# A change to a kernel

A Trainium2 kernel in Tile for eight cores. Each change is traced through the code before it is run; then its result is given, and at the end why.

## The inputs

From the reference program:

~~~python
kernel_name = 'mk_flamingo_gated_d1_seqx_r4_4de3cc'
~~~

The reference program's inputs, by name, type and shape, before any split over the cores:

~~~text
x: bfloat16 [16, 256, 512]
ctx_2048: bfloat16 [16, 256, 512]
g_xattn: bfloat16 [1]
g_ffn: bfloat16 [1]
L0_xattn_Wh: bfloat16 [4, 128, 128]
L0_xattn_wg_w: bfloat16 [512, 512]
L0_xattn_wo_w: bfloat16 [512, 512]
L0_xattn_gn_gamma: bfloat16 [512]
L0_xattn_gn_beta: bfloat16 [512]
L0_ffn_gate_w: bfloat16 [8, 512]
L0_ffn_expert_gate: bfloat16 [8, 352, 512]
L0_ffn_expert_up: bfloat16 [8, 352, 512]
L0_ffn_expert_down: bfloat16 [8, 512, 352]
L0_ffn_shared_gate: bfloat16 [704, 512]
L0_ffn_shared_up: bfloat16 [704, 512]
L0_ffn_shared_down: bfloat16 [512, 704]
~~~

## The kernel

This version passes the check below.

~~~python
import numpy as np
import concourse.bass as bass
from concourse import mybir
from concourse.libnrt import PhysicalAddress, get_dma_mask_from_physical, logical_to_physical_core_id
F32 = mybir.dt.float32
BF = mybir.dt.bfloat16
ACT = mybir.ActivationFunctionType
OP = mybir.AluOpType
X = mybir.AxisListType.X
GROUPS = [list(range(8))]
C = 112
ET = mybir.EngineType
def input_shard_spec():
    return {}
def _decay_table():
    H, S = 4, 256
    gam = 1.0 - 2.0 ** (-5.0 - np.arange(H, dtype=np.float64))
    idx = np.arange(S, dtype=np.float64)
    expo = idx[None, :] - idx[:, None]
    D = np.where(expo[None] <= 0, gam[:, None, None] ** np.minimum(expo, 0)[None], 0.0)
    D = D / np.sqrt(D.sum(axis=-1))[:, None, :] / np.sqrt(128.0)
    t = D.reshape(H, 8, 32, 2, 128).transpose(1, 4, 0, 3, 2)
    return np.ascontiguousarray(t.reshape(8, 128, H * 2 * 32)).astype(np.float32)
def _consts():
    c = np.zeros((128, 128 * 3 + C), np.float32)
    c[:, 0:128] = np.eye(128)
    c[:, 128:256] = np.triu(np.ones((128, 128)), 1)
    c[:, 256:384] = 1.0
    c[:, 384:] = np.arange(C)[None, :]
    return c
def kernel(tc, ins, outs):
    nc = tc.nc
    out = outs[0]
    x8 = ins["x"].rearrange("(r b) s d -> r (b s) d", r=8)
    xq = ins["x"].rearrange("(j b) (r s) d -> r b s j d", b=4, r=8)
    ctx = ins["ctx_2048"].rearrange("b s d -> (b s) d")
    eg = ins["L0_ffn_expert_gate"].rearrange("e i h -> (e i) h")
    eu = ins["L0_ffn_expert_up"].rearrange("e i h -> (e i) h")
    ed = ins["L0_ffn_expert_down"].rearrange("e h i -> (e h) i")
    table = nc.inline_tensor(_decay_table(), name="decay_table")
    consts_d = nc.inline_tensor(_consts(), name="small_consts")
    pid = nc.gpsimd.partition_id()
    with tc.sbuf_pool(name="cst", bufs=1) as cst, tc.sbuf_pool(name="wts", bufs=1) as wts, \
            tc.sbuf_pool(name="pha", bufs=1) as pa, tc.psum_pool(name="ps", bufs=2) as ps:
        cons = cst.tile([128, 384 + C], BF, name="cons")
        ident, tri, ones, iota = cons[:, 0:128], cons[:, 128:256], cons[:, 256:384], cons[:, 384:384 + C]
        g2b = cst.tile([128, 2], BF, name="g2b")
        tg = cst.tile([128, 2], F32, name="tg")
        gnv = cst.tile([8, 128], BF, name="gnv")
        gb = cst.tile([128, 8], F32, name="gb")
        gamf, betf = gb[:, 0:4], gb[:, 4:8]
        ones512 = cst.tile([128, 128], BF, name="ones512")
        nc.vector.memset(ones512[:], 1.0 / 512)
        mhalf = cst.tile([128, 4], F32, name="mhalf")
        gw = cst.tile([8, 512], BF, name="gw")
        gwT = cst.tile([128, 4, 8], BF, name="gwT")
        x1 = cst.tile([128, 4, 512], F32, name="x1")
        hT = cst.tile([128, 4, 512], BF, name="hT")
        wgT_a = wts.tile([128, 4, 8 * 352], BF, name="wge")
        wuT_a = wts.tile([128, 4, 8 * 352], BF, name="wue")
        wdT_a = wts.tile([128, 3, 8 * 512], BF, name="wde")
        wgT_e, wuT_e, wdT_e = ([w[:, :, e * n:(e + 1) * n] for e in range(8)] for w, n in ((wgT_a, 352), (wuT_a, 352), (wdT_a, 512)))
        wgT_s = wts.tile([128, 4, 704], BF, name="wgs")
        wuT_s = wts.tile([128, 4, 704], BF, name="wus")
        wdT_s = wts.tile([128, 6, 512], BF, name="wds")
        def mi(dt=F32, shape=(128, 512)):
            return ps.tile(list(shape), dt, name="mi", tag="mi", bufs=2)
        xs = pa.tile([128, 4, 512], BF, name="xs")
        Wh = pa.tile([128, 4, 128], BF, name="Wh")
        wg = pa.tile([128, 4, 512], BF, name="wg", tag="wg")
        wo = pa.tile([128, 4, 512], BF, name="wo")
        mask = pa.tile([128, 256], F32, name="mask")
        cN = pa.tile([128, 32, 512], BF, name="cN", tag="V")
        pct_cm = tc.sbuf_pool(name="pct", bufs=1)
        pct = pct_cm.__enter__()
        xb = pct.tile([128, 4, 512], BF, name="xb")
        cT = pct.tile([128, 4, 512], BF, name="cT")
        def load_cn(i0, i1):
            for i in range(i0, i1, 4):
                nc.sync.dma_start(out=cN[:, i:i + 4, :], in_=ctx[i * 128:(i + 4) * 128, :].rearrange("(j p) d -> p j d", p=128))
        nc.gpsimd.dma_start(out=cons[:], in_=consts_d[:, :])
        nc.sync.dma_start(out=Wh[:], in_=ins["L0_xattn_Wh"].rearrange("h d e -> d h e"))
        pid_sp = nc.sync.partition_id()
        for j in range(0, 4, 2):
            nc.sync.dma_start(out=xb[:, j:j + 2, :], in_=x8[bass.ds(pid_sp, 1), j * 128:(j + 2) * 128, :].rearrange("o (j p) d -> (o p) j d", p=128))
        nc.gpsimd.dma_start(out=mask[:], in_=table[bass.ds(pid, 1), :, :].rearrange("o p f -> (o p) f"))
        for b in range(4):
            nc.sync.dma_start(out=xs[b * 32:(b + 1) * 32, :, :], in_=xq[bass.ds(pid_sp, 1), b, :, :, :].rearrange("o s j d -> (o s) j d"))
        nc.sync.dma_start_transpose(out=cT[:], in_=ctx[bass.ds(pid_sp * 512, 512), :])
        nc.sync.dma_start(out=wg[:], in_=ins["L0_xattn_wg_w"].rearrange("(k p) j -> p k j", p=128))
        load_cn(0, 16)
        def load_ffn():
            nc.sync.dma_start_transpose(out=wgT_s[:], in_=ins["L0_ffn_shared_gate"][:, :])
            nc.sync.dma_start_transpose(out=wuT_s[:], in_=ins["L0_ffn_shared_up"][:, :])
            nc.sync.dma_start_transpose(out=wdT_s[:, 0:5, :], in_=ins["L0_ffn_shared_down"][:, 0:640])
            nc.sync.dma_start_transpose(out=wdT_s[:, 5:6, :], in_=ins["L0_ffn_shared_down"][:, 576:704])
            for e in range(4):
                nc.sync.dma_start_transpose(out=wgT_a[:, :, e * 704:(e + 1) * 704], in_=eg[e * 704:(e + 1) * 704, :])
                nc.sync.dma_start_transpose(out=wuT_a[:, :, e * 704:(e + 1) * 704], in_=eu[e * 704:(e + 1) * 704, :])
                nc.sync.dma_start_transpose(out=wdT_a[:, 0:2, e * 1024:(e + 1) * 1024], in_=ed[e * 1024:(e + 1) * 1024, 0:256])
                nc.sync.dma_start_transpose(out=wdT_a[:, 2:3, e * 1024:(e + 1) * 1024], in_=ed[e * 1024:(e + 1) * 1024, 224:352])
        sched = tc.manual_schedule(engines={ET.PE, ET.DVE, ET.Activation, ET.Pool})
        sched.__enter__()
        warm = cst.tile([128, 1], F32, name="warm")
        nc.vector.memset(warm[:], 0.0)
        nc.scalar.activation(warm[:], warm[:], ACT.Silu)
        nc.scalar.dma_start(out=gnv[0:4, :], in_=ins["L0_xattn_gn_gamma"].rearrange("(k p) -> k p", p=128))
        nc.scalar.dma_start(out=gnv[4:8, :], in_=ins["L0_xattn_gn_beta"].rearrange("(k p) -> k p", p=128))
        nc.scalar.dma_start(out=gw[:], in_=ins["L0_ffn_gate_w"][:, :])
        nc.scalar.dma_start(out=g2b[:, 0:1], in_=ins["g_xattn"].rearrange("(o n) -> o n", o=1).to_broadcast([128, 1]))
        nc.scalar.dma_start(out=g2b[:, 1:2], in_=ins["g_ffn"].rearrange("(o n) -> o n", o=1).to_broadcast([128, 1]))
        nc.vector.memset(mhalf[:], -0.5)
        nc.vector.memset(ones512[:], 1.0 / 512)
        scx = pct.tile([128, 8, 8, 32], BF, name="scx")
        scr = pct.tile([128, 8, 256], BF, name="scr")
        AT = pa.tile([128, 8, 32], BF, name="AT")
        AT2 = AT[:].rearrange("p a s -> p (a s)")
        def scores(h):
            sc = ps.tile([128, 2, 256], F32, name="sc", tag="vg", bufs=3)
            for tt in range(2):
                for b in range(2):
                    nc.tensor.matmul(sc[:, tt, :], lhsT=cT[:, h, b * 256 + tt * 128:b * 256 + tt * 128 + 128], rhs=qT[:, h, b * 256:b * 256 + 256],
                                     start=(b == 0), stop=(b == 1))
            for tt in range(2):
                (nc.vector.tensor_copy if h % 2 else nc.scalar.copy)(scx[:, :, h * 2 + tt, :], sc[:, tt, :].rearrange("p (r s) -> p r s", r=8))
        xl = pa.tile([128, 4, 512], BF, name="xl", tag="xlw")
        xlT = pa.tile([128, 4, 512], BF, name="xlT", tag="xlT")
        xbl = pct.tile([128, 4, 512], BF, name="xbl")
        xbT = pct.tile([128, 4, 512], BF, name="xbT")
        st = pa.tile([128, 4, 6], F32, name="st", bufs=2)
        def norm_stats(src, n):
            mv = pa.tile([128, 4, 2], F32, name=f"mv{n}")
            rs = pa.tile([128, 4], F32, name=f"rs{n}")
            def stat(j):
                nc.vector.bn_stats(st[:, j, :], src[:, j, :])
                nc.vector.bn_aggr(mv[:, j, :], st[:, j, :])
                if j % 2:
                    js = slice(j - 1, j + 1)
                    nc.vector.tensor_scalar(rs[:, js], mv[:, js, 1], 1e-5, None, OP.add)
                    nc.gpsimd.tensor_tensor(rs[:, js], rs[:, js], mhalf[:, js], OP.pow)
            return mv, rs, stat
        def norm_apply(src, dst, mr):
            for j in range(4):
                nc.vector.tensor_scalar(dst[:, j, :], src[:, j, :], mr[0][:, j, 0:1], mr[1][:, j:j + 1], OP.subtract, OP.mult)
        def norm_transpose(src, dst, eng):
            for h in range(4):
                tp = mi(BF)
                for j in range(4):
                    nc.tensor.transpose(tp[:, j * 128:(j + 1) * 128], src[:, j, h * 128:(h + 1) * 128], ident)
                (nc.vector.tensor_copy if eng[h] else nc.scalar.copy)(dst[:, h, :], tp[:])
        whT = pa.tile([128, 4, 128], BF, name="whT")
        Mh = pa.tile([128, 4, 128], BF, name="Mh")
        qT = pa.tile([128, 4, 512], BF, name="qT", tag="qT")
        warm_src = pct.tile([128, 512], BF, name="warm_src")
        nc.vector.memset(warm_src[:], 0.0)
        def keep_warm(n):
            wp = ps.tile([128, 512], F32, name="wp", tag="y", bufs=1)
            for _ in range(n):
                nc.tensor.matmul(wp[:], lhsT=ones512[:], rhs=warm_src[:], start=True, stop=True)
        wsum = pa.tile([128, 4], F32, name="wsum")
        Wm = pa.tile([128, 4, 128], BF, name="Wm")
        nc.vector.reduce_sum(wsum[:], Wh[:], axis=X)
        for h in range(4):
            nc.vector.tensor_scalar(Wm[:, h, :], ones512[:], wsum[:, h:h + 1], None, OP.mult)
        keep_warm(5)
        tp = mi(BF)
        for h in range(4):
            nc.tensor.transpose(tp[:, h * 128:(h + 1) * 128], Wh[:, h, :], ident)
        nc.scalar.copy(whT[:].rearrange("p h e -> p (h e)"), tp[:])
        mp = mi()
        for h in range(4):
            nc.tensor.matmul(mp[:, h * 128:(h + 1) * 128], lhsT=whT[:, h, :], rhs=whT[:, h, :], start=True, stop=True)
        nc.scalar.copy(Mh[:].rearrange("p h e -> p (h e)"), mp[:])
        keep_warm(2)
        mvb, rsb, stat_b = norm_stats(xb, "b")
        for j in range(4):
            stat_b(j)
        norm_apply(xb, xbl, (mvb, rsb))
        nc.scalar.activation(tg[:], g2b[:], ACT.Tanh)
        tp = mi(BF, (128, 40))
        nc.tensor.transpose(tp[:, 0:8], gnv[:], cons[0:8, 0:8])
        for k in range(4):
            nc.tensor.transpose(tp[:, 8 + k * 8:16 + k * 8], gw[:, k * 128:(k + 1) * 128], cons[0:8, 0:8])
        nc.scalar.copy(gb[:], tp[:, 0:8])
        nc.scalar.copy(gwT[:].rearrange("p k e -> p (k e)"), tp[:, 8:40])
        keep_warm(5)
        ccs_cm = tc.collective(replica_groups=GROUPS, shared_outs=[scr[:]], sems=1)
        ccs = ccs_cm.__enter__()
        msum = pa.tile([128, 3, 4], F32, name="msum")
        mvs = pa.tile([128, 2, 2], F32, name="mvs")
        junk = pct.tile([128, 512], BF, name="junk", bufs=2)
        for j in (2, 3):
            nc.scalar.activation(junk[:], xs[:, j, :], ACT.Identity, accum_out=msum[:, 0, j:j + 1])
        nc.vector.tensor_scalar(msum[:, 0, 2:4], msum[:, 0, 2:4], -1.0 / 512, None, OP.mult)
        for j in (2, 3):
            nc.scalar.activation(junk[:], xs[:, j, :], ACT.Square, bias=msum[:, 0, j:j + 1], accum_out=msum[:, 1, j:j + 1])
        norm_transpose(xbl, xbT, (1, 1, 1, 1))
        keep_warm(1)
        for h in range(4):
            qp = mi()
            nc.tensor.matmul(qp[:], lhsT=Mh[:, h, :], rhs=xbT[:, h, :], start=True, stop=True)
            nc.scalar.copy(qT[:, h, :], qp[:])
            if h < 2:
                keep_warm(1)
        for j in range(2):
            nc.vector.bn_stats(st[:, j, :], xs[:, j, :])
            nc.vector.bn_aggr(mvs[:, j, :], st[:, j, :])
        nc.vector.tensor_scalar(msum[:, 0, 0:2], mvs[:, :, 0], -1.0, None, OP.mult)
        nc.vector.tensor_scalar(msum[:, 2, 0:2], mvs[:, :, 1], 1e-5, None, OP.add)
        nc.vector.tensor_scalar(msum[:, 2, 2:4], msum[:, 1, 2:4], 1.0 / 512, 1e-5, OP.mult, OP.add)
        nc.gpsimd.tensor_tensor(msum[:, 2, :], msum[:, 2, :], mhalf[:], OP.pow)
        def norm_seq(j):
            nc.vector.tensor_scalar(xl[:, j, :], xs[:, j, :], msum[:, 0, j:j + 1], msum[:, 2, j:j + 1], OP.add, OP.mult)
        scores(0)
        norm_seq(0)
        norm_seq(1)
        scores(1)
        norm_seq(2)
        keep_warm(1)
        scores(2)
        scores(3)
        norm_seq(3)
        keep_warm(3)
        inc = ccs.remote_dma_broadcast_einops(scr[:], scx[:].rearrange("p r a s -> p r (a s)"), remote_sem=ccs.sems[0], rearrange="R p S f -> S p R f")
        ccs.wait_inc(ccs.sems[0], inc, acquire=[scr[:]])
        ccs_cm.__exit__(None, None, None)
        nc.vector.memset(cN[:, 16:32, 0:1], 0.0)
        nc.vector.memset(wo[:, :, 0:1], 0.0)
        nc.sync.dma_start(out=wo[:], in_=ins["L0_xattn_wo_w"].rearrange("(k p) j -> p k j", p=128))
        load_cn(16, 32)
        load_ffn()
        norm_transpose(xl, xlT, (0, 1, 0, 1))
        wT = pa.tile([128, 4, 512], BF, name="wT", tag="xlw")
        bW = pa.tile([128, 4, 512], BF, name="bW")
        def gate_w(j):
            wp = mi()
            for k in range(4):
                nc.tensor.matmul(wp[:], lhsT=wg[:, k, j * 128:(j + 1) * 128], rhs=xlT[:, k, :], start=(k == 0), stop=(k == 3))
            wr = pa.tile([128, 512], BF, name="wr", bufs=2)
            nc.scalar.activation(wr[:], wp[:], ACT.Relu)
            return wr
        def gate_scale(j, wr):
            nc.vector.tensor_scalar(wT[:, j, :], wr[:], gamf[:, j:j + 1], None, OP.mult)
            nc.vector.tensor_scalar(bW[:, j, :], wr[:], betg[:, j:j + 1], None, OP.mult)
        betg = cst.tile([128, 4], F32, name="betg")
        nc.vector.tensor_scalar(betg[:], betf, tg[:, 0:1], None, OP.mult)
        for j in range(2):
            gate_scale(j, gate_w(j))
        sc = ps.tile([128, 256], F32, name="scs", tag="y", bufs=1)
        for r in range(8):
            nc.tensor.matmul(sc[:], lhsT=ident, rhs=scr[:, r, :], start=(r == 0), stop=(r == 7))
        am = pct.tile([128, 256], F32, name="am")
        am1 = pct.tile([128, 256], F32, name="am1")
        nc.vector.tensor_tensor(am[:], sc[:], mask[:], OP.mult)
        nc.vector.tensor_scalar(am1[:], am[:], 1.0, None, OP.max)
        nc.vector.scalar_tensor_tensor(AT2, am[:], -1.0, am1[:], OP.mult, OP.max)
        for j in range(2, 4):
            gate_scale(j, gate_w(j))
        def base_mm(j):
            bp = ps.tile([128, 512], F32, name="bp", tag="oa" if j % 2 else "y", bufs=1 + j % 2)
            for k in range(4):
                nc.tensor.matmul(bp[:], lhsT=bW[:, k, j * 128:(j + 1) * 128], rhs=wo[:, k, :], start=(k == 0), stop=False)
            nc.tensor.matmul(bp[:], lhsT=ident, rhs=xs[:, j, :], start=False, stop=True)
            return bp
        oso = [pa.tile([128, 2, 4, 256], BF, name="oso", tag="qT"), pa.tile([128, 2, 4, 256], BF, name="oso1")]
        us = {}
        def attend_u(hf):
            for hp in range(2):
                uT = ps.tile([128, 2, 256], F32, name="uT", tag="oa", bufs=2)
                for hi in range(2):
                    h = hp * 2 + hi
                    for b in range(8):
                        for tt in range(2):
                            nc.tensor.matmul(uT[:, hi, b * 32:(b + 1) * 32], lhsT=cN[:, (hf * 8 + b) * 2 + tt, h * 128:(h + 1) * 128],
                                             rhs=AT[:, h * 2 + tt, :], start=(tt == 0), stop=(tt == 1))
                u = pa.tile([128, 2, 256], BF, name="u", bufs=2)
                (nc.vector.tensor_copy if hp and not hf else nc.scalar.copy)(u[:], uT[:])
                us[hf, hp] = u
        def attend_o(hf):
            Os, Oq = oso[hf][:, 0, :, :], oso[hf][:, 1, :, :]
            oTs = []
            for hp in range(2):
                oT = ps.tile([128, 2, 256], F32, name="oT", tag="vg", bufs=3)
                for hi in range(2):
                    nc.tensor.matmul(oT[:, hi, :], lhsT=Wh[:, hp * 2 + hi, :], rhs=us[hf, hp][:, hi, :], start=True, stop=True)
                oTs.append(oT)
            mu = mi(F32, (128, 256))
            for h in range(4):
                nc.tensor.matmul(mu[:], lhsT=Wm[:, h, :], rhs=us[hf, h // 2][:, h % 2, :], start=(h == 0), stop=(h == 3))
            mus = pa.tile([128, 256], F32, name="mus")
            nc.scalar.copy(mus[:], mu[:])
            for hp in range(2):
                hs = slice(hp * 2, hp * 2 + 2)
                nc.vector.tensor_tensor(Os[:, hs, :], oTs[hp][:], mus[:].rearrange("p (o t) -> p o t", o=1).to_broadcast([128, 2, 256]), OP.subtract)
                nc.scalar.activation(Oq[:, hs, :], Os[:, hs, :], ACT.Square, scale=1.0 / 64.0)
        G2 = pa.tile([128, 2, 4, 256], BF, name="G2", tag="wg")
        def center_g(hf):
            cs = slice(hf * 256, hf * 256 + 256)
            for hp in range(2):
                hs = slice(hp * 2, hp * 2 + 2)
                nc.vector.tensor_tensor(G2[:, hf, hs, :], oso[hf][:, 0, hs, :], wT[:, hs, cs], OP.mult)
        gst = [pa.tile([128, 3, 2], F32, name=f"gst{i}") for i in range(2)]
        rs2 = [pa.tile([128, 2], F32, name=f"rs2{i}") for i in range(2)]
        st2 = [pa.tile([128, 2, 6], F32, name=f"st2{i}") for i in range(2)]
        mv2 = [pa.tile([128, 2, 2], F32, name=f"mv2{i}") for i in range(2)]
        def stats(hf):
            Oq = oso[hf][:, 1, :, :]
            sp = mi(F32, (128, 2))
            for j in range(2):
                for h in range(4):
                    nc.tensor.matmul(sp[:, j:j + 1], lhsT=Oq[:, h, j * 128:(j + 1) * 128], rhs=ones[:, 0:1],
                                     start=(h == 0), stop=(h == 3))
            g = gst[hf]
            nc.vector.tensor_scalar(g[:, 0, :], sp[:], 4096.0 / 512, 1e-3, OP.mult, OP.add)
            nc.gpsimd.tensor_tensor(g[:, 1, :], g[:, 0, :], mhalf[:, 0:2], OP.pow)
        def project(hf, j):
            p1 = mi() if hf else ps.tile([128, 512], F32, name="p1", tag="vg", bufs=3)
            for k in range(4):
                nc.tensor.matmul(p1[:], lhsT=G2[:, hf, k, j * 128:(j + 1) * 128], rhs=wo[:, k, :], start=(k == 0), stop=(k == 3))
            return p1
        def residual(hf, j, p1):
            jj = hf * 2 + j
            if j == 0:
                nc.vector.tensor_scalar(gst[hf][:, 2, :], gst[hf][:, 1, :], tg[:, 0:1], None, OP.mult)
            nc.vector.scalar_tensor_tensor(x1[:, jj, :], p1[:], gst[hf][:, 2, j:j + 1], base[jj], OP.mult, OP.add)
            nc.vector.bn_stats(st2[hf][:, j, :], x1[:, jj, :])
            nc.vector.bn_aggr(mv2[hf][:, j, :], st2[hf][:, j, :])
            nc.vector.tensor_scalar(rs2[hf][:, j:j + 1], mv2[hf][:, j, 1:2], 1e-5, None, OP.add)
            nc.gpsimd.tensor_tensor(rs2[hf][:, j:j + 1], rs2[hf][:, j:j + 1], mhalf[:, 0:1], OP.pow)
        base = [x1[:, j, :] for j in range(4)]
        def base_part(j):
            bp = base_mm(j)
            nc.scalar.copy(x1[:, j, :], bp[:])
        hh = pa.tile([128, 4, 512], BF, name="hh", tag="xlT")
        def norm2(hf, j):
            jj = hf * 2 + j
            nc.vector.tensor_scalar(hh[:, jj, :], x1[:, jj, :], mv2[hf][:, j, 0:1], rs2[hf][:, j:j + 1], OP.subtract, OP.mult)
        def transpose_hh(hf, j):
            jj = hf * 2 + j
            tp = mi(BF)
            for h in range(4):
                nc.tensor.transpose(tp[:, h * 128:(h + 1) * 128], hh[:, jj, h * 128:(h + 1) * 128], ident)
            (nc.scalar.copy if j else nc.vector.tensor_copy)(hT[:, :, jj * 128:(jj + 1) * 128], tp[:].rearrange("p (h t) -> p h t", h=4))
        attend_u(0)
        attend_o(0)
        base_part(0)
        base_part(1)
        center_g(0)
        stats(0)
        p1 = [project(0, 0), project(0, 1)]
        attend_u(1)
        residual(0, 0, p1[0])
        residual(0, 1, p1[1])
        norm2(0, 0)
        base_part(2)
        transpose_hh(0, 0)
        norm2(0, 1)
        base_part(3)
        transpose_hh(0, 1)
        pct_cm.__exit__(None, None, None)
        with tc.sbuf_pool(name="pm", bufs=1) as pm:
            cwb = pm.tile([128, 4, 8], BF, name="cwb")
            Ph = [pa.tile([128, 2, 8, C], BF, name="Ph", tag="bW"), None]
            Pw = [pa.tile([128, 2, 8, C], BF, name="Pw0", tag="qT"), None]
            fullest = pm.tile([1, 3], F32, name="fullest")
            fullest_i = pm.tile([1, 1], mybir.dt.int32, name="fullest_i")
            S = {}
            rt = {}
            bc = lambda a: a.to_broadcast([128, 2, 8])
            def logits_mm(hf):
                j0 = hf * 2
                lp = mi(F32, (128, 2, 8))
                for j in range(2):
                    for k in range(4):
                        nc.tensor.matmul(lp[:, j, :], lhsT=hT[:, k, (j0 + j) * 128:(j0 + j + 1) * 128], rhs=gwT[:, k, :], start=(k == 0), stop=(k == 3))
                r = pm.tile([128, 6, 2, 8], F32, name="r", bufs=2)
                lg, tt_, ee, sel, posm, m8 = (r[:, i, :, :] for i in range(6))
                selb = pm.tile([128, 2, 8], BF, name="selb", bufs=2)
                rt[hf] = (lg, tt_, ee, sel, posm, m8, selb)
                nc.vector.tensor_copy(lg, lp[:])
                for j in range(2):
                    nc.vector.max(m8[:, j, :], lg[:, j, :])
                nc.vector.tensor_tensor(sel, lg, bc(m8[:, :, 1:2]), OP.is_ge)
                nc.vector.tensor_copy(selb[:], sel)
                nc.vector.tensor_tensor(lg, lg, bc(m8[:, :, 0:1]), OP.subtract)
                nc.scalar.activation(tt_, lg, ACT.Tanh, scale=0.5)
                nc.vector.tensor_scalar(posm, sel, -1024.0, 1024.0, OP.mult, OP.add)
            def slots(hf):
                lg, tt_, ee, sel, posm, m8, selb = rt[hf]
                pp = mi(F32, (128, 3, 8))
                nc.tensor.matmul(pp[:, 0, :], lhsT=tri, rhs=selb[:, 0, :], start=True, stop=True)
                nc.tensor.matmul(pp[:, 1, :], lhsT=ones, rhs=selb[:, 0, :], start=True, stop=False)
                nc.tensor.matmul(pp[:, 1, :], lhsT=tri, rhs=selb[:, 1, :], start=False, stop=True)
                for j in range(2):
                    nc.tensor.matmul(pp[:, 2, :], lhsT=ones, rhs=selb[:, j, :], start=(j == 0), stop=(j == 1))
                nc.vector.tensor_tensor(posm, posm, pp[:, 0:2, :], OP.add)
                nc.vector.tensor_reduce(fullest[0:1, hf:hf + 1], pp[0:1, 2, :], axis=X, op=OP.max)
                if hf:
                    nc.vector.tensor_tensor(fullest[0:1, 2:3], fullest[0:1, 0:1], fullest[0:1, 1:2], OP.max)
                    nc.vector.tensor_copy(fullest_i[0:1, :], fullest[0:1, 2:3])
            def one_hot(hf, i):
                posm = rt[hf][4]
                j, e0 = i % 2, i // 2 * 4
                nc.vector.tensor_tensor(Ph[hf][:, j, e0:e0 + 4, :], posm[:, j, e0:e0 + 4].rearrange("p (e o) -> p e o", o=1).to_broadcast([128, 4, C]),
                                        iota.rearrange("p (o c) -> p o c", o=1).to_broadcast([128, 4, C]), OP.is_equal)
            def weights(hf):
                lg, tt_, ee, sel, posm, m8, selb = rt[hf]
                ss = pm.tile([128, 2, 2], F32, name="ss", bufs=2)
                nc.vector.tensor_scalar(ee, tt_, -1.0, 1.0, OP.mult, OP.add)
                nc.vector.tensor_scalar(tt_, tt_, 1.0, None, OP.add)
                nc.vector.reciprocal(ee, ee)
                nc.vector.tensor_tensor(ee, ee, tt_, OP.mult)
                nc.vector.reduce_sum(ss[:, :, 0], ee, axis=X)
                nc.vector.tensor_tensor(ee, ee, sel, OP.mult)
                nc.vector.reduce_sum(ss[:, :, 1], ee, axis=X)
                nc.vector.scalar_tensor_tensor(ss[:, :, 1], ss[:, :, 0], 1e-20, ss[:, :, 1], OP.mult, OP.add)
                nc.vector.reciprocal(ss[:, :, 1], ss[:, :, 1])
                nc.vector.tensor_tensor(cwb[:, hf * 2:hf * 2 + 2, :], ee, bc(ss[:, :, 1:2]), OP.mult)
            def weigh(hf, q):
                for j in range(2):
                    nc.gpsimd.tensor_tensor(Pw[hf][:, j, q * 4:q * 4 + 4, :], Ph[hf][:, j, q * 4:q * 4 + 4, :],
                                            cwb[:, hf * 2 + j, q * 4:q * 4 + 4].rearrange("p (e o) -> p e o", o=1).to_broadcast([128, 4, C]), OP.mult)
            def scatter_mat(hf, q):
                s4 = pm.tile([128, 4, 256], BF, name="S", bufs=4)
                tp = mi(BF, (128, 4, 256))
                for e in range(4):
                    for j in range(2):
                        nc.tensor.transpose(tp[0:C, e, j * 128:(j + 1) * 128], Pw[hf][:, j, q * 4 + e, :], ident)
                nc.scalar.copy(s4[0:C, :, :], tp[0:C, :, :])
                S[hf, q] = s4
            ob = [pm.tile([128, 2, 512], BF, name=f"ob{i}") for i in range(2)]
            ev = pa.tile([128, 8, 2048], BF, name="ev", tag="V")
            acc = {}
            I0S = [0, 128, 256, 384, 512, 576]
            def shared_m(a, m, hf, c0, n):
                gu = ps.tile([128, 512], F32, name="gu", tag="vg", bufs=3)
                s = pm.tile([128, 256], BF, name="s", bufs=2)
                if m == 4:
                    for k in range(4):
                        nc.tensor.matmul(gu[:, 0:n], lhsT=wcomb[:, k, :], rhs=hT[:, k, hf * 256 + c0:hf * 256 + c0 + n], start=(k == 0), stop=(k == 3))
                    nc.scalar.activation(s[64:128, 0:n], gu[0:64, 0:n], ACT.Silu)
                    nc.vector.tensor_tensor(a[0:64, m, c0:c0 + n], s[64:128, 0:n], gu[64:128, 0:n], OP.mult)
                    return
                for half, w in ((0, wgT_s), (1, wuT_s)):
                    for k in range(4):
                        nc.tensor.matmul(gu[:, half * 256 + c0:half * 256 + c0 + n], lhsT=w[:, k, I0S[m]:I0S[m] + 128],
                                         rhs=hT[:, k, hf * 256 + c0:hf * 256 + c0 + n], start=(k == 0), stop=(k == 3))
                nc.scalar.activation(s[:, 0:n], gu[:, c0:c0 + n], ACT.Silu)
                nc.vector.tensor_tensor(a[:, m, c0:c0 + n], s[:, 0:n], gu[:, 256 + c0:256 + c0 + n], OP.mult)
            def shared_down(a, j, dst, start, stop, d0=0, d1=512):
                for m in range(6):
                    nc.tensor.matmul(dst[:, 0:d1 - d0], lhsT=a[:, m, j * 128:(j + 1) * 128], rhs=wdT_s[:, m, d0:d1], start=start and m == 0, stop=stop and m == 5)
            def new_acc(hf):
                acc[hf] = [ps.tile([128, 512], F32, name="acc", tag="oa", bufs=2) for _ in range(2)]
            def leftovers():
                cwo = pm.tile([128, 4, 8], F32, name="cwo")
                for hf in range(2):
                    sel, posm = rt[hf][3], rt[hf][4]
                    o = cwo[:, hf * 2:hf * 2 + 2, :]
                    nc.vector.scalar_tensor_tensor(o, posm, float(C), sel, OP.is_ge, OP.mult)
                    nc.vector.tensor_tensor(o, o, cwb[:, hf * 2:hf * 2 + 2, :], OP.mult)
                    nc.vector.tensor_scalar(o, o, tg[:, 1:2], None, OP.mult)
                with tc.For_i(0, 8) as e:
                    a = pm.tile([128, 3, 512], BF, name="a", bufs=2)
                    s = pa.tile([128, 4, 512], BF, name="s_all", tag="qT")
                    for m, i0 in enumerate([0, 128, 224]):
                        gp, up = (ps.tile([128, 512], F32, name="gu", tag="vg", bufs=3) for _ in range(2))
                        for p_, w in ((gp, wgT_a), (up, wuT_a)):
                            for k in range(4):
                                nc.tensor.matmul(p_[:], lhsT=w[:, k, bass.ds(e * 352 + i0, 128)], rhs=hT[:, k, :], start=(k == 0), stop=(k == 3))
                        nc.scalar.activation(s[:, m, :], gp[:], ACT.Silu)
                        nc.vector.tensor_tensor(a[:, m, :], s[:, m, :], up[:], OP.mult)
                    for jj in range(4):
                        yp = mi()
                        for m in range(3):
                            n = 96 if m == 1 else 128
                            nc.tensor.matmul(yp[:], lhsT=a[0:n, m, jj * 128:(jj + 1) * 128], rhs=wdT_a[0:n, m, bass.ds(e * 512, 512)],
                                             start=(m == 0), stop=(m == 2))
                        nc.vector.scalar_tensor_tensor(x1[:, jj, :], yp[:], cwo[:, jj, bass.ds(e, 1)], x1[:, jj, :], OP.mult, OP.add)
            xes, gus, aes, yes = {}, {}, {}, {}
            def r_gather(hf, e):
                xp = mi(F32, (128, 4 * C))
                for c in range(4):
                    for j in range(2):
                        nc.tensor.matmul(xp[:, c * C:(c + 1) * C], lhsT=hh[:, hf * 2 + j, c * 128:(c + 1) * 128],
                                         rhs=Ph[hf][:, j, e, :], start=(j == 0), stop=(j == 1))
                xe = pm.tile([128, 4, C], BF, name="xe", bufs=2)
                nc.vector.tensor_copy(xe[:].rearrange("p c n -> p (c n)"), xp[:])
                xes[hf, e] = xe
            def r_gateup(hf, e):
                xe = xes.pop((hf, e))
                gp, up = (ps.tile([128, 3 * C], F32, name="gu", tag="vg", bufs=3) for _ in range(2))
                s = pm.tile([128, 3 * C], BF, name="se", bufs=2)
                ae = pm.tile([128, 3 * C], BF, name="ae", bufs=2)
                for p_, w in ((gp, wgT_e[e]), (up, wuT_e[e])):
                    for m, i0 in enumerate([0, 128, 224]):
                        for k in range(4):
                            nc.tensor.matmul(p_[:, m * C:(m + 1) * C], lhsT=w[:, k, i0:i0 + 128], rhs=xe[:, k, :], start=(k == 0), stop=(k == 3))
                    if p_ is gp:
                        nc.scalar.activation(s[:], gp[:], ACT.Silu)
                nc.vector.tensor_tensor(ae[:], s[:], up[:], OP.mult)
                aes[hf, e] = ae
            def r_down(hf, e):
                ae = aes.pop((hf, e))
                yp = ps.tile([128, 512], F32, name="yp", tag="y", bufs=1)
                for m in range(3):
                    n = 96 if m == 1 else 128
                    nc.tensor.matmul(yp[0:C, :], lhsT=ae[0:n, m * C:(m + 1) * C], rhs=wdT_e[e][0:n, m, :], start=(m == 0), stop=(m == 2))
                ye = pm.tile([128, 512], BF, name="ye", bufs=2)
                nc.scalar.copy(ye[0:C, :], yp[0:C, :])
                yes[hf, e] = ye
            def r_scatter(hf, e, start, stop):
                ye = yes.pop((hf, e))
                for j in range(2):
                    nc.tensor.matmul(acc[hf][j][:], lhsT=S[hf, e // 4][0:C, e % 4, j * 128:(j + 1) * 128], rhs=ye[0:C, :],
                                     start=start, stop=stop or (hf == 1 and j == 1 and e == 7))
            def finish_tile(hf, j, d0=0, d1=512):
                nc.vector.scalar_tensor_tensor(ob[hf][:, j, d0:d1], acc[hf][j][:, d0:d1], tg[:, 1:2], x1[:, hf * 2 + j, d0:d1], OP.mult, OP.add)
            pieces_out = [(ob[0][:].rearrange("p j d -> p (j d)"), 0, 1024), (ob[1][:, 0, 0:256], 1024, 1280), (ob[1][:, 0, 256:512], 1280, 1536),
                          (ob[1][:, 1, 0:256], 1536, 1792), (ob[1][:, 1, 256:512], 1792, 2048)]
            def send_all(cc):
                for arm in tc.SwitchCoreId([ET.Pool]):
                    first = arm.logical - arm.logical % 8
                    phys = [logical_to_physical_core_id(first + r, arm.node_id_4, trn_type="TRN2") for r in range(8)]
                    rank = arm.logical % 8
                    to = PhysicalAddress.from_phys(phys[0])
                    counts = [bin(get_dma_mask_from_physical(p, phys[0])).count("1") for p in phys]
                    for k, (src, c0, c1) in enumerate(pieces_out):
                        cc.remote_dma(ev[:, rank, c0:c1], src, remote_sem=cc.sems[k], pid=to.pnc, routing_id=arm.pa.rid,
                                      dma_engine_mask=get_dma_mask_from_physical(phys[rank], phys[0]))
                    if rank == 0:
                        for k, (src, c0, c1) in enumerate(pieces_out):
                            cc.wait_inc(cc.sems[k], sum(counts), acquire=[ev[:, :, c0:c1]])
            def store(jj, d0=0, d1=512):
                for b4 in range(4):
                    nc.sync.dma_start(out=out[jj * 4 + b4, :, d0:d1].rearrange("(r s) d -> s r d", r=8),
                                      in_=ev[b4 * 32:(b4 + 1) * 32, :, jj * 512 + d0:jj * 512 + d1])
            wcomb = pm.tile([128, 4, 128], BF, name="wcomb")
            nc.scalar.copy(wcomb[:, :, 0:64], wgT_s[:, :, 512:576])
            nc.scalar.copy(wcomb[:, :, 64:128], wuT_s[:, :, 512:576])
            logits_mm(0)
            a0 = pm.tile([128, 6, 256], BF, name="a", bufs=2)
            nc.gpsimd.memset(a0[64:128, 4, :], 0.0)
            attend_o(1)
            shared_m(a0, 0, 0, 0, 256)
            slots(0)
            for m in range(1, 5):
                shared_m(a0, m, 0, 0, 256)
                one_hot(0, m - 1)
            shared_m(a0, 5, 0, 0, 256)
            center_g(1)
            weights(0)
            weigh(0, 0)
            weigh(0, 1)
            r_gather(0, 0)
            new_acc(0)
            shared_down(a0, 0, acc[0][0], True, False)
            r_gather(0, 1)
            shared_down(a0, 1, acc[0][1], True, False)
            stats(1)
            r_gateup(0, 0)
            scatter_mat(0, 0)
            Ph[1] = pm.tile([128, 2, 8, C], BF, name="P1", tag="P")
            seq = [(hf, e) for hf in range(2) for e in range(8)]
            n = len(seq)
            for i in range(n + 1):
                if i == 3:
                    transpose_hh(1, 1)
                if i + 2 < n:
                    r_gather(*seq[i + 2])
                if i + 1 < n:
                    r_gateup(*seq[i + 1])
                if i < n:
                    r_down(*seq[i])
                if i == n - 1:
                    a1 = pm.tile([128, 6, 256], BF, name="a", bufs=2)
                    nc.gpsimd.memset(a1[64:128, 4, :], 0.0)
                    shared_m(a1, 0, 1, 0, 128)
                if i >= 1:
                    hf, e = seq[i - 1]
                    if (hf, e) == (1, 0):
                        new_acc(1)
                    if i == n:
                        shared_m(a1, 1, 1, 0, 128)
                        shared_m(a1, 2, 1, 0, 128)
                    r_scatter(hf, e, start=(hf == 1 and e == 0), stop=(hf == 0 and e == 7))
                    if (hf, e) == (0, 7):
                        for j in range(2):
                            finish_tile(0, j)
                if i == 0:
                    scatter_mat(0, 1)
                    residual(1, 0, project(1, 0))
                elif i == 1:
                    residual(1, 1, project(1, 1))
                    norm2(1, 0)
                elif i == 2:
                    norm2(1, 1)
                    transpose_hh(1, 0)
                elif i == 3:
                    logits_mm(1)
                elif i == 4:
                    cc_cm = tc.collective(replica_groups=GROUPS, shared_outs=[ev[:]], sems=5)
                    cc = cc_cm.__enter__()
                    slots(1)
                    for q in range(2):
                        one_hot(1, q)
                elif i == 5:
                    for q in range(2, 4):
                        one_hot(1, q)
                    weights(1)
                    Pw[1] = pa.tile([128, 2, 8, C], BF, name="Pw1", tag="xlw")
                    weigh(1, 0)
                    weigh(1, 1)
                elif i == 6:
                    most = nc.values_load(fullest_i[0:1, 0:1], min_val=0, max_val=256)
                    with tc.If(most > C):
                        leftovers()
                elif i == 7:
                    scatter_mat(1, 0)
                elif i == 8:
                    scatter_mat(1, 1)
            nc.vector.scalar_tensor_tensor(x1[:, 3, :], acc[1][1][:], tg[:, 1:2], x1[:, 3, :], OP.mult, OP.add)
            for m in range(3, 6):
                shared_m(a1, m, 1, 0, 128)
            shared_m(a1, 0, 1, 128, 128)
            shared_m(a1, 1, 1, 128, 128)
            shared_down(a1, 0, acc[1][0], False, True)
            finish_tile(1, 0, 0, 256)
            finish_tile(1, 0, 256, 512)
            for m in range(2, 6):
                shared_m(a1, m, 1, 128, 128)
            for d0 in (0, 256):
                dp = mi(F32, (128, 256))
                shared_down(a1, 1, dp, True, True, d0, d0 + 256)
                nc.vector.scalar_tensor_tensor(ob[1][:, 1, d0:d0 + 256], dp[:], tg[:, 1:2], x1[:, 3, d0:d0 + 256], OP.mult, OP.add)
            send_all(cc)
            with tc.If(pid_sp == 0):
                store(0)
                store(1)
                for jj in (2, 3):
                    store(jj, 0, 256)
                    store(jj, 256, 512)
            cc_cm.__exit__(None, None, None)
            sched.__exit__(None, None, None)
~~~

## The check

Each version is built for the chip and then run in the instruction-level simulator with its race detector on. The run must end, and the outputs must be finite and agree with the reference within bounds. A version can fail by a data race, a semaphore race, a deadlock, NaN or inf, wrong values, a read of memory that it has not written, or a refusal by the build. The simulator fills memory that was never written with NaN and refuses most reads of bytes that still belong to an earlier tile. Tile gives a tile its slot at its first write; tiles of one tag take their slots in the order in which the code first writes them, while other ready work may be reordered; a deadlock over slots is found when the kernel is built.

## Change 1, to the kernel above

~~~diff
--- before.py
+++ after.py
@@ -8,7 +8,7 @@
 OP = mybir.AluOpType
 X = mybir.AxisListType.X
 GROUPS = [list(range(8))]
-C = 112
+C = 104
 ET = mybir.EngineType
 def input_shard_spec():
     return {}
@@ -257,7 +257,7 @@
         for j in range(2, 4):
             gate_scale(j, gate_w(j))
         def base_mm(j):
-            bp = ps.tile([128, 512], F32, name="bp", tag="oa" if j % 2 else "y", bufs=1 + j % 2)
+            bp = ps.tile([128, 512], F32, name="bp", tag="oa" if j == 1 else "y", bufs=2 if j == 1 else 1)
             for k in range(4):
                 nc.tensor.matmul(bp[:], lhsT=bW[:, k, j * 128:(j + 1) * 128], rhs=wo[:, k, :], start=(k == 0), stop=False)
             nc.tensor.matmul(bp[:], lhsT=ident, rhs=xs[:, j, :], start=False, stop=True)
@@ -277,7 +277,6 @@
                 (nc.vector.tensor_copy if hp and not hf else nc.scalar.copy)(u[:], uT[:])
                 us[hf, hp] = u
         def attend_o(hf):
-            Os, Oq = oso[hf][:, 0, :, :], oso[hf][:, 1, :, :]
             oTs = []
             for hp in range(2):
                 oT = ps.tile([128, 2, 256], F32, name="oT", tag="vg", bufs=3)
@@ -289,6 +288,10 @@
                 nc.tensor.matmul(mu[:], lhsT=Wm[:, h, :], rhs=us[hf, h // 2][:, h % 2, :], start=(h == 0), stop=(h == 3))
             mus = pa.tile([128, 256], F32, name="mus")
             nc.scalar.copy(mus[:], mu[:])
+            return oTs, mus
+        def center(hf, om):
+            oTs, mus = om
+            Os, Oq = oso[hf][:, 0, :, :], oso[hf][:, 1, :, :]
             for hp in range(2):
                 hs = slice(hp * 2, hp * 2 + 2)
                 nc.vector.tensor_tensor(Os[:, hs, :], oTs[hp][:], mus[:].rearrange("p (o t) -> p o t", o=1).to_broadcast([128, 2, 256]), OP.subtract)
@@ -340,9 +343,9 @@
             tp = mi(BF)
             for h in range(4):
                 nc.tensor.transpose(tp[:, h * 128:(h + 1) * 128], hh[:, jj, h * 128:(h + 1) * 128], ident)
-            (nc.scalar.copy if j else nc.vector.tensor_copy)(hT[:, :, jj * 128:(jj + 1) * 128], tp[:].rearrange("p (h t) -> p h t", h=4))
+            nc.vector.tensor_copy(hT[:, :, jj * 128:(jj + 1) * 128], tp[:].rearrange("p (h t) -> p h t", h=4))
         attend_u(0)
-        attend_o(0)
+        center(0, attend_o(0))
         base_part(0)
         base_part(1)
         center_g(0)
@@ -355,7 +358,7 @@
         base_part(2)
         transpose_hh(0, 0)
         norm2(0, 1)
-        base_part(3)
+        om1 = attend_o(1)
         transpose_hh(0, 1)
         pct_cm.__exit__(None, None, None)
         with tc.sbuf_pool(name="pm", bufs=1) as pm:
@@ -535,15 +538,16 @@
                 for b4 in range(4):
                     nc.sync.dma_start(out=out[jj * 4 + b4, :, d0:d1].rearrange("(r s) d -> s r d", r=8),
                                       in_=ev[b4 * 32:(b4 + 1) * 32, :, jj * 512 + d0:jj * 512 + d1])
+            logits_mm(0)
+            a0 = pm.tile([128, 6, 256], BF, name="a", bufs=2)
+            nc.gpsimd.memset(a0[64:128, 4, :], 0.0)
+            center(1, om1)
+            base_part(3)
+            shared_m(a0, 0, 0, 0, 256)
+            slots(0)
             wcomb = pm.tile([128, 4, 128], BF, name="wcomb")
             nc.scalar.copy(wcomb[:, :, 0:64], wgT_s[:, :, 512:576])
             nc.scalar.copy(wcomb[:, :, 64:128], wuT_s[:, :, 512:576])
-            logits_mm(0)
-            a0 = pm.tile([128, 6, 256], BF, name="a", bufs=2)
-            nc.gpsimd.memset(a0[64:128, 4, :], 0.0)
-            attend_o(1)
-            shared_m(a0, 0, 0, 0, 256)
-            slots(0)
             for m in range(1, 5):
                 shared_m(a0, m, 0, 0, 256)
                 one_hot(0, m - 1)
@@ -564,12 +568,12 @@
             seq = [(hf, e) for hf in range(2) for e in range(8)]
             n = len(seq)
             for i in range(n + 1):
-                if i == 3:
-                    transpose_hh(1, 1)
                 if i + 2 < n:
                     r_gather(*seq[i + 2])
                 if i + 1 < n:
                     r_gateup(*seq[i + 1])
+                if i == 3:
+                    transpose_hh(1, 1)
                 if i < n:
                     r_down(*seq[i])
                 if i == n - 1:
~~~

### Trace

1. The hunks in order.
- `C` goes from 112 to 104: `cons`/`iota` width, `Ph`, `Pw`, `S`, `xe`, `se`, `ae`, `ye` rows, and the `most > C` test.
- `base_mm`: j=3 moves from tag "oa" to tag "y" (bufs 1).
- `attend_o` is split: matmuls and `mus` stay, the subtraction and square become `center`.
- `transpose_hh`: the j=1 evacuation goes from scalar to vector.
- `center(0, attend_o(0))` replaces the call for half 0.
- `base_part(3)` is replaced by `om1 = attend_o(1)` before `transpose_hh(0, 1)`.
- `center(1, om1)` and `base_part(3)` are put after `logits_mm(0)` and the memset of a0. `wcomb` is built after `slots(0)`.
- `transpose_hh(1, 1)` moves behind the gather and gateup of i=3.

2. C=104, shapes. `_consts` uses C for both the array width and `c[:, 384:]`, so `cons` and `consts_d` are 488 wide together. `xp` is 4·104 = 416 fp32 = 1664 B, one bank; `gu` is 312 fp32. `tp` in `scatter_mat` is 4·256·2 = 2048 B, one bank, written at rows 0:104; `s4[0:C]` copies only those rows. `r_scatter` reads `S[...][0:C]` and `ye[0:C, :]`, both 104 rows written. Each transpose there writes 128 two-byte elements from an even, 4-byte aligned offset, so the pairwise word write that the Trainium skill's PSUM page describes places every element correctly. All partition starts are 0. `Ph` is 2·8·104·2 = 3328 B against bW's 4096 B in the same tag. Space only shrinks.

3. C=104, values. Does a row at position 104 to 111 vanish? `one_hot` compares `posm` with 0..103, so it gets no column. `fullest` takes the maximum count over experts for each half, and `tc.If(most > C)` calls `leftovers()` once a count is 105 or more. There `posm >= float(C)` times `sel` picks exactly positions 104 and up, since unselected rows carry +1024 but sel 0. A count of 104 fills positions 0..103 and needs nothing. Every selected row is handled once. The integers are exact in bf16 iota and fp32 posm.
Could the branch now be taken and find an input missing? At i=6 `cwb` of both halves is written (`weights(0)`, `weights(1)` at i=5), `hT` columns 384:512 at i=3, and x1[:, 3] at i=1. The loop over e uses `a[0:96, 1]` for i0=128 and then i0=224, covering 0..351 once. `x1` gets its sum before `finish_tile(0, j)` reads it at i=8. `s_all` shares tag qT with `Pw[0]`, last read by `scatter_mat(0, 1)` at i=0. The branch gives the right sum.

4. PSUM tag "y", one slot. First-write order: `wp` tiles, `scs`, bp(0), bp(2), bp(3), then `yp` tiles. bp(3) needs bp(2) released, by `nc.scalar.copy(x1[:, 2, :], bp[:])`, issued before on ACT. That copy waits only for bp(2)'s matmuls, earlier on PE. yp of `r_down(0, 0)` comes after bp(3)'s copy. Closed.
Tag "oa", two slots, up to `new_acc(0)`: uT, uT, bp(1), uT, uT, acc, acc. Third uT waits for the second uT's `u` copy on vector, long issued; the fourth waits for bp(1)'s scalar copy, issued in `base_part(1)` before. `new_acc(0)` waits for the half-1 `u` copies, issued in `attend_u(1)`. No cycle. The total stays 2+3+1+2 = 8 banks.

5. PSUM tag "vg", three slots, with oT tiles now held longer. Half 0: oT→0, oT→1, p1(0,0)→2, p1(0,1)→0, after `center(0)` has read oT. Half 1: oT→1, oT→2, the latter after `residual(0, 0)` on DVE, issued before `attend_o(1)`. Is any vg tile written before `center(1)` frees these? Between them stand `transpose_hh(0, 1)` (mi) and `logits_mm(0)` (mi); the first `gu` is `shared_m(a0, 0, ...)` after `center(1, om1)`. Its slot is 0, freed by `residual(0, 1)`; the next two wait for the DVE subtractions, which are earlier on DVE. No deadlock.

6. Tag "mi", two slots, in the new order: tp(0,0), mu(1), tp(0,1), lp, pp. tp(0,1) waits for tp(0,0)'s vector copy, which precedes it. lp waits for the `mus` copy on ACT, whose source is `mu`, finished earlier on PE. pp waits for tp(0,1)'s vector copy. DVE reaches that copy after `norm2(0, 1)`; PE's transposes depend on that same norm2. Engine orders agree.

7. `mus` has one pa slot. Half 1's scalar copy must follow the reads in `center(0)`, which DVE issued far earlier. `center(1)` reads the returned tile; nothing writes a third one between. `us[1, 0]` and `us[1, 1]` are written by `attend_u(1)` on ACT before `attend_o(1)`. `Wm` and `Wh` are in pa. So closing pct between attend and center frees nothing that is still read: oT is in ps, mus in pa, oso1 in pa.
`center` takes one PSUM input, oTs, plus SBUF `mus`, so the one-PSUM-input rule holds. Square reads `Os` and writes `Oq`, both inside `oso[1]`, before `center_g(1)` and `stats(1)`.

8. bW against Ph. `Ph[0]` is `pa.tile(..., tag="bW")`, called before `base_part(3)` now reads `bW[:, k, 384:512]`. Is bW overwritten? The slot goes over at Ph's first write, `one_hot(0, 0)` on DVE, which stands after `base_part(3)` and `shared_m(a0, 1, ...)`. bW's release depends on all its accessors, so one_hot waits for bp(3)'s matmuls. Those wait for the y slot only, not for anything behind one_hot. Neither a stale read nor a cycle. `wo` and `xs` have tags of their own.
x1[:, 3, :] is written by `base_part(3)` and first read as `base[3]` in `residual(1, 1)` at i=1. Closed.

9. `wcomb`. Its first reader is `shared_m(a0, 4, ...)` in the loop `for m in range(1, 5)`; the two scalar copies stand directly before that loop. m=0 uses `wgT_s`/`wuT_s`. The name is a closure variable bound before the m=4 call. ACT waits for the shared-weight transposes, which the Silu of m=0 needs in any case.

10. `transpose_hh` copy on DVE: bf16 PSUM into bf16 SBUF, one input, legal; PSUM is only read. The `transpose_hh(1, 1)` move at i=3: `norm2(1, 1)` is at i=2; `logits_mm(1)` comes later in i=3. r_gather(0, 5) takes `hh` of half 0 and reads no hT; its mi tile is emptied by a vector copy before. r_gateup(0, 4) uses vg only. The gather for (1, 0), at i=6, reads hh, and Ph[1] is complete at i=5. Fine.

11. Engine-order check over the new stretch. PE: base 2, transposes (0,0), oT/mu, transposes (0,1), logits, base 3, gu 0. DVE: norm2(0,0), copy, norm2(0,1), copy, logits chain, subtractions, product, slots. ACT: copy bp(2), mus, tanh, squares, copy bp(3), silu. Each wait points to an instruction earlier in this common order.

12. Weighing. No fault stands. The riskiest new access is the late read of bW after the `Ph` tile call, closed by `one_hot(0, m - 1)` being Ph's first write and coming after `base_part(3)`. Next is the long hold of two vg slots, closed by `center(1, om1)` ahead of the first `gu`. A small residue remains for the overflow branch, which C=104 makes likelier to run. The forecast is a pass.

Verdict before the run: it passes the check (chance of passing: 88 in 100).

### Result

The version passed the check.

## Why change 1 passed

A near version deadlocked:

~~~text
concourse.bass_interp.DeadlockException: Deadlock detected!
Tile Ph_702 (needed by I-769, InstTensorTensor from kernel.py::407) is waiting for a slot of tag 'bW' of pool 'pha' (bufs=1); all of that tag's slots are held by bW_393.
Tile gu_805 (needed by I-807, InstMatmult from kernel.py::449) is waiting for a slot of tag 'vg' of pool 'ps' (bufs=3); all of that tag's slots are held by gu_770, gu_783, gu_796.
Tile s_797 (needed by I-802, InstActivation from kernel.py::444) is waiting for a slot of tag 's' (without tag= or offset=, a tile's tag is its name) of pool 'pm' (bufs=2); all of that tag's slots are held by s_771, s_784.
[cut]
~~~

From that version to this one:

~~~diff
--- before.py
+++ after.py
@@ -543,4 +543,5 @@
             nc.gpsimd.memset(a0[64:128, 4, :], 0.0)
             center(1, om1)
+            base_part(3)
             shared_m(a0, 0, 0, 0, 256)
             slots(0)
@@ -561,5 +562,4 @@
             r_gather(0, 1)
             shared_down(a0, 1, acc[0][1], True, False)
-            base_part(3)
             stats(1)
             r_gateup(0, 0)
~~~

`Ph[0]` takes the single slot of tag "bW". Its first write is `one_hot(0, 0)` on DVE, and the slot is released only when every accessor of `bW` is done. The last accessor is `base_part(3)`, through `lhsT=bW[:, k, j * 128:(j + 1) * 128]`. Here that call stands directly after `center(1, om1)`, before the first `shared_m` and before any `one_hot`, so its matmuls depend on nothing behind the one-hot.

The near version issued it after `shared_down(a0, 1, acc[0][1], True, False)`. Its message says `Ph_702` waits for the slot held by `bW_393`. DVE stops there, so the multiplies that would release the `gu` and `s` tiles never run. `gu_770`, `gu_783` and `gu_796` are likely m = 2, 3 and 4, with `s_771` and `s_784` held by m = 2 and 3. `gu_805`, likely m = 5, finds no "vg" slot, so PE never reaches the `base_part(3)` matmuls that would release `bW`. `s_797`, likely m = 4, stalls ACT as well.

The deciding rule comes from the message and the stated slot behaviour: a slot changes hands at the new tile's first write, after the old tile's accessors. Manual scheduling of PE and DVE keeps the written order and closes the cycle.

On a chip. No chip run of this version is shown, and a pass in the simulator leaves that open.

The trace in hindsight. The forecast was right. Step 8 decided it: it put the late `bW` read against `Ph`'s first write, and the near version's message shows that cycle once the order is reversed. Steps 4 to 6 and 11 close the other slot chains; recounted, the banks are 2+3+1+2 = 8 and `Ph` is 3328 B against 4096 B.

Step 8 has one false phrase: "Those wait for the y slot only". The bp(3) matmuls also need the data in `bW`, `wo` and `xs`, and PE issues them behind the `logits_mm(0)` matmuls. All of these precede `one_hot(0, 0)`, so the conclusion stands.

The pass settles the slot doubts. Whether any input filled an expert beyond 104 and took `leftovers()` is not shown.

To carry over. When a read of an old tile is moved later and another tile shares its one-slot tag, check that the last read is issued before the new tile's first write. If it is not, check whether the reading engine can reach it while the writing engine stands blocked.
